# A change to a kernel

A Trainium2 kernel in raw Bass. Each change is traced through the code before it is run; then its result is given, and at the end why.

## The inputs

From the reference program:

~~~python
kernel_name = 'mk_perceiver_d1_seqx_r4_e07e36'
~~~

The reference program's inputs, by name, type and shape:

~~~text
x: float32 [64, 32, 512]
ctx_2048: float32 [64, 257, 512]
itok_BxS_0_1023: int32 [64, 32]
L0_xattn_W_kvc: float32 [512, 128]
L0_xattn_W_dq: float32 [512, 192]
L0_xattn_W_uq: float32 [192, 2048]
L0_xattn_W_qr: float32 [192, 1024]
L0_xattn_W_uk: float32 [128, 2048]
L0_xattn_W_kr: float32 [128, 64]
L0_xattn_W_uv: float32 [128, 2048]
L0_xattn_W_o: float32 [2048, 512]
L0_attn_Wq: float32 [512, 512]
L0_attn_Wk: float32 [512, 512]
L0_attn_Wv: float32 [512, 512]
L0_attn_Wo: float32 [512, 512]
L0_ffn_w_gate: float32 [2048, 512]
L0_ffn_w_up: float32 [2048, 512]
L0_ffn_w_down: float32 [512, 2048]
~~~

## The kernel

This version passes the check below. Parts that the changes do not touch are left out, as marked.

~~~python
from contextlib import ExitStack
import concourse.bass as bass
from concourse import mybir
F32 = mybir.dt.float32
BF16 = mybir.dt.bfloat16
I32 = mybir.dt.int32
ALU = mybir.AluOpType
ACT = mybir.ActivationFunctionType
AX = mybir.AxisListType
P = 128
D = 512
DC = D // P
B, LQ, LK = 64, 32, 257
TB = P // LQ
TILES = B // TB
PAIRS = TILES // 2
H, HD, QC, KVC, R = 16, 128, 192, 128, 64
QC1 = QC - P
LM = LK - 1
KT = LM // P
LOOKBACK = 8
XSCALE = float(1.0 / (HD + R) ** 0.5)
NEG = -float(2 ** 100)
# ... lines 24 to 26 left out
F = 2048
FCH = F // P
MAGIC = float(3 * 2 ** 22)
def after(eng, sem, count):
    if not isinstance(count, int) or count > 0:
        eng.wait_ge(sem, count)
def build(nc, x, ctxT, seg, Wkvc, Wkr2, Wdq, WuqT, WukT, WuvT, Wo, Wqr,
          Sq, Sk, Sv, So, Wffn, tab_k, tab_q, tab_s, tab_i, out):
    with ExitStack() as top:
        def sbt(ctx, name, shape, dt=F32):
            return ctx.enter_context(nc.sbuf_tensor(name, shape, dt))
        x_all = sbt(top, "x_all", [P, TILES, D])
        ident = sbt(top, "ident", [P, P])
# ... lines 40 to 49 left out
def cross_attention(nc, ctx, x_all, ident, wsum, x, ctxT, seg, Wkvc, Wkr2, Wdq, WuqT, WukT, WuvT,
                    Wo, Wqr, Wffn, tab_k, tab_q, tab_i):
    def sb(name, shape, dt=F32):
        return ctx.enter_context(nc.sbuf_tensor(name, shape, dt))
    def sem(name):
        return ctx.enter_context(nc.semaphore(name))
    wkvc = sb("wkvc", [P, DC, KVC])
    wkr = sb("wkr", [P, P])
    wdq = sb("wdq", [P, DC, QC])
# ... lines 59 to 76 left out
    kvr = sb("kvr", [P, 2, KT, KVC])
# ... lines 78 to 80 left out
    dist = sb("dist", [P, LK])
    mask = sb("mask", [P, LK])
# ... lines 83 to 90 left out
    wch = sb("wch", [P, 2, 3, P])
    wpart = sb("wpart", [P, 3, B])
# ... lines 93 to 95 left out
    yt = arena[:, 8192:12288].rearrange("p (u h c) -> p u h c", u=2, h=H)
    pt = arena[:, 12288:13312].rearrange("p (k c) -> p k c", k=KT)
# ... lines 98 to 101 left out
    xn = pr[:].rearrange("p u g k -> p u (g k)")[:, :, 0:D]
    xnt = cx[:, :, 0:D].rearrange("p u (c q) -> p u c q", c=DC)
# ... lines 104 to 106 left out
    veps = sb("veps", [P, 1])
    rstd = sb("rstd", [P, 1])
# ... lines 109 to 115 stand in the diff
        id_set = sem("ident_set")
        bnd = sem("ln_stats")
# ... lines 118 to 120 left out
        xn_s = sem("xn_ready")
# ... lines 122 to 124 left out
        qcc_s = sem("q_latent_copied")
# ... lines 126 to 131 left out
        NBANK = 4
        def copy_product(copy, what, g, i):
            src = ps[:, i % NBANK, :]
            if what == "qn0":
                return copy(wqn0[:, 4 * g:4 * g + 4, :].rearrange("p h c -> p (h c)"), src)
            if what == "qn1":
                return copy(wqn1[:, 4 * g:4 * g + 4, :].rearrange("p h c -> p (h c)"), src[0:QC1, :])
            return copy(wvo[:, g, :], src)
# ... lines 140 to 147 stand in the diff
                sp.dma_start(wo_st, Wo).then_inc(w_in[4], 16)
                sp.dma_start(wkvc[:], Wkvc).then_inc(w_in[5], 16)
                sp.dma_start(wkr[:], Wkr2).then_inc(w_in[5], 16)
                sp.dma_start(wqr0[:], Wqr[0:P, :]).then_inc(w_in[6], 16)
                sp.dma_start(wqr1[:], Wqr[P:QC, :]).then_inc(w_in[6], 16)
                sp.dma_start(tk[:], tab_k).then_inc(k_in, 16)
                sp.dma_start(tq[:], tab_q).then_inc(k_in, 16)
                sp.dma_start(iota[:], tab_i).then_inc(k_in, 16)
                sp.dma_start(seg_i[:], seg).then_inc(k_in, 16)
                sp.wait_ge(k_in, 64)
                sp.wait_ge(w_in[5], 32)
                sp.wait_ge(w_in[6], 32)
# ... lines 160 to 171 left out
            def _(dve):
                dve.wait_ge(x_in, 16)
                def norm_tile(p, u):
                    t = 2 * p + u
                    dve.bn_stats(stats[:], x_all[:, bass.ds(t, 1), :]).then_inc(bnd, 1)
# ... lines 177 to 180 left out
                    dve.tensor_scalar(veps[:], mv[:, 1:2], EPS, None, ALU.add).then_inc(ve_s, 1)
                    if not isinstance(p, int):
                        dve.wait_ge(xt_s, t - 1)
# ... lines 184 to 204 stand in the diff
                        copy_product(dve.tensor_copy, what, g, i).then_inc(prepd_s, 1)
            @block.scalar
            def _(act):
                def turn_copy(p, u):
# ... lines 209 to 212 left out
                    act.copy(xnt[:, u, :, :].rearrange("p c q -> p (c q)"), ps[:, 4 + u, :]).then_inc(xtc_s, 1)
# ... lines 214 to 218 left out
                for i, (what, g) in enumerate(items):
                    if i % 2 == 0:
                        act.wait_ge(prep_s, i + 1)
                        copy_product(act.copy, what, g, i).then_inc(prepa_s, 1)
            @block.tensor
            def _(pe):
                pe.wait_ge(id_set, 1)
                def turn(p, u):
                    t = 2 * p + u
                    pe.wait_ge(xn_s, t + 1)
                    if not isinstance(p, int):
                        pe.wait_ge(xtc_s, t - 1)
                    for c in range(DC):
                        last = pe.transpose(ps[:, 4 + u, c * P:(c + 1) * P], xn[:, u, c * P:(c + 1) * P], ident[:])
# ... lines 233 to 244 stand in the diff
                pe.wait_ge(w_in[0], 16)
                turn(0, 1)
# ... lines 247 to 270 left out
        wc_in = [sem("ffn_chunk_loaded0"), sem("ffn_chunk_loaded1")]
        qcur_s = sem("latent_tile_ready")
        qn_done, qn_cp = sem("qn_done"), sem("qn_copied")
        qr_done, qr_read = sem("qr_done"), sem("qr_read")
# ... lines 275 to 281 left out
        cseg_s, dist_s, mask_s = sem("cseg_ready"), sem("dist_ready"), sem("mask_ready")
# ... lines 283 to 288 left out
        o_done, o_cp = sem("o_done"), sem("o_copied")
        c_done, c_add = sem("out_done"), sem("out_added")
        wpart_s = sem("ffn_chunk_summed")
        wsum_s = sem("ffn_sum_zeroed")
        S = ps[:, 0:2, :].rearrange("p a (g k) -> p (a g) k", g=2)
        R0, R1, R2, R3, R4, CB = (ps[:, 2 + i, :] for i in range(6))
# ... lines 295 to 298 left out
        with nc.Block() as block:
# ... lines 300 to 322 left out
                def pair(p):
                    for s, n, t, j in slots(p):
                        if j == 0 and not (isinstance(p, int) and p == PAIRS - 1):
                            pool.wait_ge(qr_done, 4 * t + 4)
                            take(t + 2, s // 4)
                        if not (isinstance(p, int) and p == PAIRS - 1 and s >= 4):
                            add_rope(n + 4)
# ... lines 330 to 338 left out
            def _(dve):
# ... lines 340 to 360 left out
                def copy_t1(m):
                    dve.wait_ge(t1_done, m + 1)
                    after(dve, o_done, m)
                    dve.tensor_copy(pt[:, 1, :], R2).then_inc(t1_cp, 1)
                def residual(t):
                    dve.wait_ge(c_done, t + 1)
                    dve.tensor_tensor(x_all[:, bass.ds(t, 1), :], CB, x_all[:, bass.ds(t, 1), :], ALU.add).then_inc(c_add, 1)
                def pair(p):
                    first = isinstance(p, int) and p == 0
                    lastp = isinstance(p, int) and p == PAIRS - 1
                    dve.tensor_scalar(cseg[:], seg_i[:, bass.ds(8 * p, 8)], -1.0, float(LOOKBACK // 2), ALU.mult, ALU.add).then_inc(cseg_s, 1)
                    for s, n, t, j in slots(p):
                        u = s % 2
                        dve.wait_ge(kv_done, n + 1)
# ... lines 375 to 388 stand in the diff
                        dve.tensor_tensor(kp_last[:], R1[:, LM:LK], tk[:, LM:LK], ALU.mult).then_inc(kr_read, 1)
                        dve.wait_ge(kr_read, n + 1)
# ... lines 391 to 398 stand in the diff
                        dve.wait_ge(s_done, n + 1)
                        after(dve, t1_done, n - 1)
                        dve.tensor_scalar(smask[:], mask[:, LM:LK], XSCALE, None, ALU.mult)
                        for g in range(4):
                            last = dve.tensor_tensor_reduce(pr[:, u, g, :], S[:, g, :], mask[:, 0:LM], 1.0, 2 * NEG,
                                                            ALU.add, ALU.max, mx[:, g:g + 1])
# ... lines 405 to 410 stand in the diff
                with dve.Fori(1, PAIRS - 1) as p:
                    pair(p)
                pair(PAIRS - 1)
# ... lines 414 to 420 left out
                dve.wait_ge(wpart_s, B)
                dve.tensor_reduce(wsum[:, 0:3], wpart[:], AX.X, ALU.add)
            @block.scalar
            def _(act):
                def copy_qn(a, u, j):
                    act.wait_ge(qn_done, a + 1)
                    act.copy(qn[:, u, :, j, :].rearrange("p b (h q) -> p h b q", h=4),
                             R3.rearrange("p (h b q) -> p h b q", h=4, b=TB)).then_inc(qn_cp, 1)
# ... lines 429 to 432 left out
                def copy_t0(m):
                    act.wait_ge(t0_done, m + 1)
                    after(act, o_done, m)
                    act.copy(pt[:, 0, :], R1).then_inc(t0_cp, 1)
                def copy_o(m, tile, ty, j, u):
# ... lines 438 to 444 stand in the diff
                    lastp = isinstance(p, int) and p == PAIRS - 1
                    for s, n, t, j in slots(p):
                        u = s % 2
                        if s == 0:
                            act.wait_ge(cseg_s, p + 1)
                        after(act, mask_s, n)
                        act.activation(dist[:], iota[:], ACT.Square, bias=cseg[:, s:s + 1]).then_inc(dist_s, 1)
                        if not (lastp and s >= 4):
                            if j == 0:
                                after(act, s_done, 4 * t)
                            copy_qn(n + 4, 1 - s // 4, j)
                        act.wait_ge(kvr_done, n + 1)
                        after(act, o_done, n - 1)
                        act.copy(kvr[:, u, :, :].rearrange("p k c -> p (k c)"), R2[:, 0:KT * KVC]).then_inc(kvr_cp, 1)
                        if not (first and s == 0):
                            copy_t0(n - 1)
                        if not (lastp and s >= 4):
# ... lines 462 to 474 stand in the diff
                pair(0)
                with act.Fori(1, PAIRS - 1) as p:
# ... lines 477 to 481 left out
            def _(pe):
# ... lines 483 to 502 left out
                def out_product(ty, h0, h1):
                    for h in range(h0, h1):
                        last = pe.matmul(CB, yt[:, ty, h, :], wvo[:, h, :], start=(h == 0), stop=(h == H - 1))
                    if h1 == H:
                        last.then_inc(c_done, 1)
                def o_product(m, u):
# ... lines 509 to 515 stand in the diff
                    lastp = isinstance(p, int) and p == PAIRS - 1
                    for s, n, t, j in slots(p):
                        u = s % 2
                        more = not (lastp and s >= 4)
                        nt = 1 - s // 4
                        back = not (first and s == 0)
                        pe.wait_ge(cx_in[u], 64 * p + 16 * (s // 2) + 16)
                        pe.wait_ge(qrt_cp, n + 4 if more else B)
                        after(pe, kvt_s, n)
                        for c in range(DC):
                            last = pe.matmul(R0[:, 0:LK], wkvc[:, c, :], cx[:, u, c * LK:(c + 1) * LK],
                                             start=(c == 0), stop=(c == DC - 1))
                        last.then_inc(kv_done, 1)
                        if more:
# ... lines 530 to 536 stand in the diff
                        after(pe, t0_cp, n - 1)
# ... lines 538 to 540 left out
                        for k in range(KT):
                            last = pe.transpose(R2[:, k * KVC:(k + 1) * KVC], kvt[:, u, k * P:(k + 1) * P], ident[:])
# ... lines 543 to 548 stand in the diff
                        pe.wait_ge(qn_cp, 4 * t + 4)
# ... lines 550 to 560 left out
                        if j in HEADS and not (first and s < 4):
                            if j == 1:
                                pe.wait_ge(o_cp, 4 * t)
# ... lines 564 to 570 stand in the diff
                    if a == 0:
# ... lines 572 to 589 left out
def self_attention(nc, ctx, x_all, ident, wsum, wt, wsc, Sq, Sk, Sv, So, Wffn, tab_s):
    def sb(name, shape, dt=F32):
        return ctx.enter_context(nc.sbuf_tensor(name, shape, dt))
    def sem(name):
        return ctx.enter_context(nc.semaphore(name))
    G = SH // 4
# ... lines 596 to 602 left out
    xn = sb("s_xn", [P, 2, D])
    xnt = sb("s_xnt", [P, DC, P])
# ... lines 605 to 614 left out
    pt = sb("s_pt", [P, G, P])
# ... lines 616 to 625 left out
    set_s = sem("self_constants_set")
    mean_done, mean_cp, mean_c2, mean_s = sem("mean_done"), sem("mean_copied"), sem("mean_clipped"), sem("mean_ready")
    wneg_s, wt_s = sem("ffn_negative_ready"), sem("ffn_ternary_ready")
    bn_s, mv_s, ve_s, rstd_s, xn_s = (sem("s_" + k) for k in ("bn", "mean_var", "var_eps", "rstd", "xn_ready"))
    xt_done, xt_cp = sem("s_xn_turned"), sem("s_xn_turned_copied")
    qk_done, qk_read, qk_sum = sem("s_qk_done"), sem("s_qk_read"), sem("s_qk_added")
    v_done, v_cp = sem("s_v_done"), sem("s_v_copied")
    qt_done, qbd_d, qbd_a = sem("s_q_turned"), sem("s_qbd_dve"), sem("s_qbd_act")
# ... lines 634 to 636 left out
    pt_done, pt_cp = sem("s_probs_turned"), sem("s_probs_turned_copied")
    av_done, ot_d, ot_a = sem("s_values_done"), sem("s_values_dve"), sem("s_values_act")
    y_done, res_s = sem("s_out_done"), sem("s_out_added")
    with ExitStack() as pctx:
        ps = pctx.enter_context(nc.psum_tensor("s_ps", [P, 8, 512], F32))
        XT, QT = ps[:, 0, :], ps[:, 0, :]
# ... lines 643 to 649 stand in the diff
        with nc.Block() as block:
            @block.sync
            def _(sp):
                for w, src in ((wq, Sq), (wk, Sk), (wv, Sv)):
                    sp.dma_start(w[:], src).then_inc(w_in, 16)
                sp.dma_start(ts[:], tab_s).then_inc(w_in, 16)
                sp.dma_start(wo[:], So).then_inc(o_in, 16)
                def load(p):
                    for u, n in steps(p):
                        if not isinstance(p, int):
                            sp.wait_ge(wt_s, n - 1)
                        sp.dma_start(wraw[:, u, :, :], Wffn[:, :, bass.ds(n * D, D)]).then_inc(wr_in[u], 16)
# ... lines 662 to 683 left out
                def pair(p):
                    for u, n in steps(p):
                        if not (isinstance(p, int) and n == 0):
                            scale_probs(n - 1)
                        add_rope(n)
                        if not (isinstance(p, int) and n == TILES - 1):
                            rsqrt(n + 1)
# ... lines 691 to 697 left out
            def _(dve):
# ... lines 699 to 737 left out
                def values(n):
                    dve.wait_ge(av_done, n + 1)
                    after(dve, y_done, n)
                    for h in (0, 1):
                        r = slice(32 * h, 32 * h + 32)
                        last = dve.tensor_copy(ot[r, :, :, :], AV[r, :, :, h, :].rearrange("p b g q -> p g b q"))
                    last.then_inc(ot_d, 1)
# ... lines 745 to 751 left out
                def residual(n):
                    dve.wait_ge(y_done, n + 1)
                    dve.tensor_tensor(x_all[:, bass.ds(n, 1), :], YB, x_all[:, bass.ds(n, 1), :], ALU.add).then_inc(res_s, 1)
# ... lines 755 to 764 left out
                def pair(p):
                    for u, n in steps(p):
                        more = not (isinstance(p, int) and n == TILES - 1)
                        back = not (isinstance(p, int) and n == 0)
                        if back:
                            softmax_back(n - 1)
                        if more:
                            norm_stats(n + 1)
                        rope(n)
                        if more:
                            norm(n + 1, 1 - u)
                        if back:
                            values(n - 1)
                        queries(n)
                        ternary(p, u, n)
                        if back:
                            residual(n - 1)
                        softmax_front(n)
# ... lines 783 to 789 left out
                dve.tensor_scalar(wsc[:], wmean[:], 1.0 / 127.0, None, ALU.mult).then_inc(mean_s, 1)
# ... lines 791 to 795 left out
                softmax_back(TILES - 1)
                values(TILES - 1)
# ... lines 798 to 803 stand in the diff
                    act.copy(pt[:].rearrange("p g q -> p (g q)"), PT).then_inc(pt_cp, 1)
                def values(n):
                    act.wait_ge(av_done, n + 1)
                    after(act, y_done, n)
                    for h in (2, 3):
                        r = slice(32 * h, 32 * h + 32)
                        last = act.copy(ot[r, :, :, :], AV[r, :, :, h, :].rearrange("p b g q -> p g b q"))
                    last.then_inc(ot_a, 1)
# ... lines 812 to 826 stand in the diff
                            r = slice(32 * h, 32 * h + 32)
                            last = act.copy(qbd[r, :, 32 * h:32 * h + 32], QT[r, :].rearrange("p (a q) -> p a q", q=LQ))
# ... lines 829 to 852 stand in the diff
                    after(pe, ot_d, n)
                    after(pe, ot_a, n)
                    for g in range(G):
                        for b in range(TB):
                            r = slice(32 * b, 32 * b + 32)
                            last = pe.matmul(ps[:, 3 + b, g * P:(g + 1) * P], vb[r, u, g * P:(g + 1) * P], pt[r, g, :],
                                             start=True, stop=True)
                    last.then_inc(av_done, 1)
# ... lines 861 to 865 left out
                    last.then_inc(y_done, 1)
# ... lines 867 to 890 stand in the diff
                        last.then_inc(qt_done, 1)
                        after(pe, ot_d, n)
                        after(pe, ot_a, n)
                        for g in range(G):
                            last = pe.transpose(KTB[:, g * P:(g + 1) * P], qk[:, 1, g * P:(g + 1) * P], ident[:])
                        last.then_inc(kt_done, 1)
                        if back:
                            if isinstance(p, int) and n == 1:
                                pe.wait_ge(o_in, 16)
# ... lines 900 to 905 stand in the diff
                            last = pe.matmul(SB[:, a * LQ:(a + 1) * LQ], qbd[:, a, :], kt[:, g, b * LQ:(b + 1) * LQ],
                                             start=True, stop=True)
                        last.then_inc(sc_done, 1)
# ... lines 909 to 918 stand in the diff
def feed_forward(nc, ctx, x_all, ident, wt, wsc, out):
    def sb(name, shape, dt=F32):
        return ctx.enter_context(nc.sbuf_tensor(name, shape, dt))
    def sem(name):
        return ctx.enter_context(nc.semaphore(name))
# ... lines 924 to 929 stand in the diff
    xqt = sb("f_xqt", [P, DC, P], BF16)
    sg = sb("f_sg", [P, 2, D])
    hb = sb("f_h", [P, F])
    hq = sb("f_hq", [P, F], BF16)
    hqt = sb("f_hqt", [P, FCH, P], BF16)
    xm, xm2, xinv, x127 = (sb("f_" + k, [P, 1]) for k in ("xm", "xm2", "xinv", "x127"))
# ... lines 936 to 945 left out
    set_s = sem("f_constants_set")
    idb_s = sem("f_ident_ready")
    bn_s, mv_s, ve_s, rstd_s, xn_s = (sem("f_" + k) for k in ("bn", "mean_var", "var_eps", "rstd", "xn_ready"))
    xm_s, xm2_s, xinv_s, x127_s, xr_s, xq_s = (sem("f_" + k) for k in ("xmax", "xclip", "xinv", "x127", "xrounded", "xq"))
    xt_done, xt_cp = sem("f_x_turned"), sem("f_x_turned_copied")
    g_done, u_done, sg_s, h_s = sem("f_gate_done"), sem("f_up_done"), sem("f_silu_ready"), sem("f_h_ready")
    hm4_s, hm_s, hm2_s, hinv_s, h127_s, hr_s, hq_s = (sem("f_" + k) for k in ("hmax4", "hmax", "hclip", "hinv", "h127", "hrounded", "hq"))
    ht_done, ht_d, ht_a = sem("f_h_turned"), sem("f_h_turned_dve"), sem("f_h_turned_act")
    y_done, res_s, out_s = sem("f_down_done"), sem("f_added"), sem("out_stored")
    with ExitStack() as pctx:
# ... lines 956 to 958 left out
        XT = pctx.enter_context(nc.psum_tensor("f_xt", [P, 2 * D], BF16))
        HT = pctx.enter_context(nc.psum_tensor("f_ht", [P, F], BF16))
# ... lines 961 to 963 left out
        with nc.Block() as block:
            @block.sync
            def _(sp):
                with sp.Fori(0, TILES) as n:
                    sp.wait_ge(res_s, n + 1)
                    sp.dma_start(out[bass.ds(n * P, P), :], x_all[:, bass.ds(n, 1), :].rearrange("p a d -> p (a d)")).then_inc(out_s, 16)
                sp.wait_ge(out_s, 16 * TILES)
            @block.gpsimd
# ... lines 972 to 982 stand in the diff
                    dve.bn_stats(stats[:], x_all[:, bass.ds(n, 1), :]).then_inc(bn_s, 1)
# ... lines 984 to 986 left out
                    dve.wait_ge(mv_s, n + 1)
# ... lines 988 to 993 stand in the diff
                    dve.tensor_reduce(xm[:], xn[:], AX.X, ALU.max, apply_absolute_value=True).then_inc(xm_s, 1)
                def scale_x(n, u):
# ... lines 996 to 998 left out
                    dve.tensor_scalar(gu[:, u, :], wsc[:, 0:2], xm2[:, 0:1], None, ALU.mult)
# ... lines 1000 to 1011 stand in the diff
                    if c == 0:
                        after(dve, hq_s, n)
                    dve.scalar_tensor_tensor(hb[:, c * D:(c + 1) * D], UB[:, c % 2, :], gu[:, u, 1:2], sg[:, c % 2, :],
                                             ALU.mult, ALU.mult).then_inc(h_s, 1)
                    dve.wait_ge(h_s, 4 * n + c + 1)
                    dve.tensor_reduce(hm4[:, c:c + 1], hb[:, c * D:(c + 1) * D], AX.X, ALU.max, apply_absolute_value=True).then_inc(hm4_s, 1)
                def scale_h(n, u):
                    dve.wait_ge(hm4_s, 4 * n + 4)
                    dve.tensor_reduce(hm[:], hm4[:], AX.X, ALU.max).then_inc(hm_s, 1)
# ... lines 1021 to 1026 left out
                    dve.tensor_scalar(h127[:], hinv[:], 127.0, None, ALU.mult).then_inc(h127_s, 1)
                def quantise_h(n):
                    dve.wait_ge(hr_s, n + 1)
                    after(dve, ht_done, n)
                    dve.tensor_scalar(hq[:], hb[:], MAGIC, None, ALU.subtract).then_inc(hq_s, 1)
# ... lines 1032 to 1038 stand in the diff
                                             x_all[:, bass.ds(n, 1), :].rearrange("p a d -> p (a d)"), ALU.mult, ALU.add).then_inc(res_s, 1)
                def pair(p):
                    for u, n in steps(p):
                        more = not (isinstance(p, int) and n == TILES - 1)
                        back = not (isinstance(p, int) and n == 0)
                        if back:
                            quantise_h(n - 1)
                        if more:
                            norm_stats(n + 1)
                        hidden(n, 0, u)
                        if more:
                            norm(n + 1)
                        hidden(n, 1, u)
# ... lines 1052 to 1068 stand in the diff
                pair(PAIRS - 1)
                quantise_h(TILES - 1)
                copy_turned(TILES - 1)
# ... lines 1072 to 1077 stand in the diff
                    act.copy(xqt[:].rearrange("p c q -> p (c q)"), XT[:, 0:D]).then_inc(xt_cp, 1)
# ... lines 1079 to 1098 stand in the diff
                    pair(p)
                pair(PAIRS - 1)
                copy_turned(TILES - 1)
            @block.tensor
            def _(pe):
                def turn_x(n):
                    pe.wait_ge(xq_s, n + 1)
                    after(pe, xt_cp, n)
# ... lines 1107 to 1119 stand in the diff
                    for c in range(FCH):
                        last = pe.matmul(YB[:], hqt[:, c, :], wt[:, 2, c * D:(c + 1) * D], start=(c == 0), stop=(c == FCH - 1))
                    last.then_inc(y_done, 1)
                def pair(p):
# ... lines 1124 to 1129 stand in the diff
                                                 start=(k == 0), stop=(k == DC - 1))
                            last.then_inc(g_done, 1)
                            after(pe, h_s, 4 * n + c - 1)
                            for k in range(DC):
                                last = pe.matmul(UB[:, c % 2, :], xqt[:, k, :], wt[:, 1, k * F + c * D:k * F + (c + 1) * D],
                                                 start=(k == 0), stop=(k == DC - 1))
                            last.then_inc(u_done, 1)
                        if not (isinstance(p, int) and n == TILES - 1):
                            turn_x(n + 1)
                        if not (isinstance(p, int) and n == 0):
                            down(n - 1)
                pe.wait_ge(idb_s, 1)
                turn_x(0)
                pair(0)
# ... lines 1144 to 1149 stand in the diff
    import concourse.bacc as bacc
    from concourse.bass_utils import run_bass_kernel_spmd
# ... lines 1152 to 1198 left out
~~~

## The check

Each version is built for the chip and then run in the instruction-level simulator with its race detector on. The run must end, and the outputs must be finite and agree with the reference within bounds. A version can fail by a data race, a semaphore race, a deadlock, NaN or inf, wrong values, a read of memory that it has not written, or a refusal by the build. The simulator fills memory that was never written with NaN and refuses most reads of bytes that still belong to an earlier tile. The race detector takes semaphore waits and drains, with what follows from them, as order. Queue order serves between TensorE's matmuls and transposes, except in the row-tile case below; on another engine it does not order a compute instruction's write after an earlier compute instruction's read, whatever the distance. It also counts as data races, when nothing orders them, two engines on one PSUM bank and 32-partition quadrant, reads included; two matmuls from different row tiles of one tiling mode into one bank and quadrant; and two Pool instructions in which different Q7 cores both read or both write the same 16 partitions, the cores being counted from each operand's start partition. A wait on an engine's compute instruction covers its earlier compute instructions. Most reads of SBUF or PSUM bytes last written under another tensor's name are refused, padding included.

## Change 1, to the kernel above

~~~diff
--- before.py
+++ after.py
@@ -109,7 +109,7 @@
     power = sb("power", [P, 1])
     with ExitStack() as pctx:
         ps = pctx.enter_context(nc.psum_tensor("ps", [P, 8, 512], F32))
-        x_in = sem("x_loaded")
+        x_in, x_in2 = sem("x_loaded"), sem("x_rest_loaded")
         w_in = [sem(f"weights_loaded{i}") for i in range(8)]
         k_in = sem("tables_loaded")
         pw_set = sem("power_set")
@@ -140,8 +140,9 @@
         with nc.Block() as block:
             @block.sync
             def _(sp):
-                sp.dma_start(x_all[:], x).then_inc(x_in, 16)
+                sp.dma_start(x_all[:, 0:2, :], x[:, 0:2, :]).then_inc(x_in, 16)
                 sp.dma_start(wdq[:], Wdq).then_inc(w_in[0], 16)
+                sp.dma_start(x_all[:, 2:TILES, :], x[:, 2:TILES, :]).then_inc(x_in2, 16)
                 sp.dma_start(wuq_st, WuqT).then_inc(w_in[1], 16)
                 sp.dma_start(wuk_st, WukT).then_inc(w_in[2], 16)
                 sp.dma_start(wuv_st, WuvT).then_inc(w_in[3], 16)
@@ -184,21 +185,21 @@
                     dve.wait_ge(rstd_s, t + 1)
                     dve.tensor_scalar(xn[:, u, :], x_all[:, bass.ds(t, 1), :], mv[:, 0:1], rstd[:, 0:1],
                                       ALU.subtract, ALU.mult).then_inc(xn_s, 1)
-                    if isinstance(p, int) and u == 0:
-                        return
-                    latent_copy(t - 1)
-                def latent_copy(t):
+                    if not isinstance(p, int):
+                        latent_copy(t - 2, u)
+                def latent_copy(t, u):
                     dve.wait_ge(qc_s, t + 1)
-                    b = 6 + (t % 2) if isinstance(t, int) else None
-                    src = ps[:, 6, :]
+                    src = ps[:, 6 + u, :]
                     dve.tensor_copy(qc0[:, bass.ds(t * P, P)], src[:, 0:P])
                     dve.tensor_copy(qc1[:, bass.ds(t * P, P)], src[0:QC1, P:2 * P]).then_inc(qcc_s, 1)
                 norm_tile(0, 0)
                 norm_tile(0, 1)
+                dve.wait_ge(x_in2, 16)
                 with dve.Fori(1, PAIRS) as p:
                     norm_tile(p, 0)
                     norm_tile(p, 1)
-                latent_copy(TILES - 1)
+                latent_copy(TILES - 2, 0)
+                latent_copy(TILES - 1, 1)
                 for i, (what, g) in enumerate(items):
                     if i % 2 == 1:
                         dve.wait_ge(prep_s, i + 1)
@@ -233,12 +234,11 @@
                     last.then_inc(xt_s, 1)
                 def latent(t, u):
                     pe.wait_ge(xtc_s, t + 1)
-                    if not isinstance(t, int) or t:
-                        pe.wait_ge(qcc_s, t)
+                    after(pe, qcc_s, t - 1)
                     for c in range(DC):
-                        pe.matmul(ps[:, 6, 0:P], wdq[:, c, 0:P], xnt[:, u, c, :], start=(c == 0), stop=(c == DC - 1))
+                        pe.matmul(ps[:, 6 + u, 0:P], wdq[:, c, 0:P], xnt[:, u, c, :], start=(c == 0), stop=(c == DC - 1))
                     for c in range(DC):
-                        last = pe.matmul(ps[0:QC1, 6, P:2 * P], wdq[:, c, P:QC], xnt[:, u, c, :],
+                        last = pe.matmul(ps[0:QC1, 6 + u, P:2 * P], wdq[:, c, P:QC], xnt[:, u, c, :],
                                          start=(c == 0), stop=(c == DC - 1))
                     last.then_inc(qc_s, 1)
                 turn(0, 0)
@@ -375,14 +375,9 @@
                         after(dve, o_cp, n - 1)
                         dve.tensor_copy(kvt[:, u, LM:LK], R0[:, LM:LK])
                         dve.tensor_scalar(kvt[:, u, 0:LM], R0[:, 0:LM], R0[:, LM:LK], None, ALU.subtract).then_inc(kvt_s, 1)
-                        if j == 0 and not (first and s <= 4):
-                            residual(t - 2)
                         if not (first and s == 0):
                             total(n - 1)
-                        if not (first and s == 0):
                             scale_probs(n - 1, 1 - u)
-                        dve.wait_ge(dist_s, n + 1)
-                        dve.tensor_scalar(mask[:], dist[:], LOOKBACK ** 2 / 4 + 0.5, NEG, ALU.is_gt, ALU.mult).then_inc(mask_s, 1)
                         dve.wait_ge(kr_done, n + 1)
                         after(dve, s_done, n)
                         dve.scalar_tensor_tensor(kp[:], R1[:, 0:LM], R1[:, LM:LK], tk[:, 0:LM], ALU.add, ALU.mult)
@@ -391,8 +386,8 @@
                         dve.tensor_scalar(kp[:], kp[:], kp_last[:, 0:1], None, ALU.subtract).then_inc(kp_s, 1)
                         if not (lastp and s >= 4):
                             rope(n + 4)
-                        dve.wait_ge(wc_in[u], 64 * p + 16 * (s // 2) + 16)
-                        dve.tensor_reduce(wpart[:, :, bass.ds(n, 1)], wch[:, u, :, :], AX.X, ALU.add, apply_absolute_value=True).then_inc(wpart_s, 1)
+                        dve.wait_ge(dist_s, n + 1)
+                        dve.tensor_scalar(mask[:], dist[:], LOOKBACK ** 2 / 4 + 0.5, NEG, ALU.is_gt, ALU.mult).then_inc(mask_s, 1)
                         if not (first and s == 0):
                             copy_t1(n - 1)
                         dve.wait_ge(mask_s, n + 1)
@@ -405,6 +400,10 @@
                         last.then_inc(s_read, 1)
                         dve.wait_ge(s_read, n + 1)
                         dve.tensor_scalar(nb[:], mx[:], mask[:, LM:LK], -XSCALE, ALU.max, ALU.mult).then_inc(nb_s, 1)
+                        if j == 0 and not (first and s <= 4):
+                            residual(t - 2)
+                        dve.wait_ge(wc_in[u], 64 * p + 16 * (s // 2) + 16)
+                        dve.tensor_reduce(wpart[:, :, bass.ds(n, 1)], wch[:, u, :, :], AX.X, ALU.add, apply_absolute_value=True).then_inc(wpart_s, 1)
                 for a in range(4):
                     rope(a)
                 pair(0)
@@ -438,7 +437,7 @@
                     act.wait_ge(o_done, m + 1)
                     if j == 0:
                         after(act, c_done, tile - 1)
-                    act.activation(yt[:, ty, :, j * LQ:(j + 1) * LQ], R3.rearrange("p (h q) -> p h q", h=H),
+                    act.activation(yt[:, ty, :, j * LQ:(j + 1) * LQ], R4.rearrange("p (h q) -> p h q", h=H),
                                    ACT.Identity, bias=kvt[:, u, LM:LK]).then_inc(o_cp, 1)
                 def pair(p):
                     first = isinstance(p, int) and p == 0
@@ -462,13 +461,13 @@
                             copy_qrt(n + 4, 1 - s // 4, j)
                         act.wait_ge(nb_s, n + 1)
                         for g in range(4):
+                            if g == 2 and j == 0 and not (first and s == 0):
+                                copy_o(n - 1, t - 1, 1 - s // 4, 3, 1 - u)
                             act.activation(pr[:, u, g, :], pr[:, u, g, :], ACT.Exp, bias=nb[:, g:g + 1],
                                            scale=XSCALE, accum_out=rsum[:, g:g + 1])
                         act.activation(e_last[:], nb[:], ACT.Exp, bias=smask[:, 0:1]).then_inc(exp_s, 1)
-                        if not (first and s == 0):
-                            pj = (j - 1) % 4
-                            tile, ty = (t, s // 4) if j else (t - 1, 1 - s // 4)
-                            copy_o(n - 1, tile, ty, pj, 1 - u)
+                        if j:
+                            copy_o(n - 1, t, s // 4, j - 1, 1 - u)
                 for a in range(4):
                     copy_qn(a, 0, a)
                     copy_qrt(a, 0, a)
@@ -509,7 +508,7 @@
                     pe.wait_ge(t0_cp, m + 1)
                     pe.wait_ge(t1_cp, m + 1)
                     for k in range(KT):
-                        last = pe.matmul(R3, kvr[:, u, k, :], pt[:, k, :], start=(k == 0), stop=(k == KT - 1))
+                        last = pe.matmul(R4, kvr[:, u, k, :], pt[:, k, :], start=(k == 0), stop=(k == KT - 1))
                     last.then_inc(o_done, 1)
                 def pair(p):
                     first = isinstance(p, int) and p == 0
@@ -530,7 +529,6 @@
                             if j == 0:
                                 pe.wait_ge(qcur_s, t + 2)
                             pe.wait_ge(qn_cp, n + 4)
-                            after(pe, o_cp, n - 1)
                             qn_product(nt, j)
                         pe.wait_ge(kvt_s, n + 1)
                         after(pe, kr_read, n)
@@ -543,6 +541,7 @@
                         last.then_inc(kvr_done, 1)
                         if more:
                             pe.wait_ge(qr_read, n + 4)
+                            after(pe, o_cp, n - 1)
                             qr_product(nt, j)
                         pe.wait_ge(kp_s, n + 1)
                         after(pe, s_read, n)
@@ -564,7 +563,7 @@
                                 after(pe, c_add, t - 1)
                             out_product(1 - s // 4, *HEADS[j])
                         if back:
-                            pe.wait_ge(qn_cp, n + 5 if more else B)
+                            pe.wait_ge(qr_read, n + 5 if more else B)
                             after(pe, o_cp, n - 1)
                             o_product(n - 1, 1 - u)
                 for a in range(4):
@@ -643,7 +642,7 @@
         QK = ps[:, 1:3, :]
         AV = ps[:, 3:7, :].rearrange("p b (g h q) -> p b g h q", g=G, h=4)
         KTB, YB, SB = ps[:, 3, :], ps[:, 4, :], ps[:, 5, :]
-        PT, V = ps[:, 7, :], ps[:, 7, :]
+        PT, V = ps[:, 7, :], ps[:, 1, :]
         def steps(p):
             for u in range(2):
                 yield u, 2 * p + u
@@ -798,6 +797,10 @@
                 residual(TILES - 1)
             @block.scalar
             def _(act):
+                def tokens(n):
+                    act.wait_ge(xt_done, n + 1)
+                    after(act, v_done, n)
+                    act.copy(xnt[:].rearrange("p c q -> p (c q)"), XT).then_inc(xt_cp, 1)
                 def probs(n):
                     act.wait_ge(pt_done, n + 1)
                     after(act, av_done, n)
@@ -812,15 +815,13 @@
                 def pair(p):
                     for u, n in steps(p):
                         back = not (isinstance(p, int) and n == 0)
-                        act.wait_ge(xt_done, n + 1)
-                        after(act, v_done, n)
-                        act.copy(xnt[:].rearrange("p c q -> p (c q)"), XT).then_inc(xt_cp, 1)
                         if back:
                             probs(n - 1)
-                            values(n - 1)
                         act.wait_ge(v_done, n + 1)
                         after(act, av_done, n - 1)
                         act.copy(vb[:, u, :], V).then_inc(v_cp, 1)
+                        if back:
+                            values(n - 1)
                         act.wait_ge(qt_done, n + 1)
                         after(act, sc_done, n)
                         for h in (2, 3):
@@ -829,24 +830,34 @@
                         last.then_inc(qbd_a, 1)
                         act.wait_ge(kt_done, n + 1)
                         act.copy(kt[:].rearrange("p g q -> p (g q)"), KTB).then_inc(kt_cp, 1)
+                        if not (isinstance(p, int) and n == TILES - 1):
+                            tokens(n + 1)
                         act.wait_ge(sub_s, n + 1)
                         act.activation(pr[:], pr[:], ACT.Exp, scale=SSCALE).then_inc(exp_s, 1)
                 act.wait_ge(set_s, 2)
+                tokens(0)
                 pair(0)
-                with act.Fori(1, PAIRS) as p:
+                with act.Fori(1, PAIRS - 1) as p:
                     pair(p)
+                pair(PAIRS - 1)
                 probs(TILES - 1)
                 values(TILES - 1)
             @block.tensor
             def _(pe):
+                def tokens_turn(n, u):
+                    pe.wait_ge(xn_s, n + 1)
+                    for c in range(DC):
+                        last = pe.transpose(XT[:, c * P:(c + 1) * P], xn[:, u, c * P:(c + 1) * P], ident[:])
+                    last.then_inc(xt_done, 1)
                 def probs_turn(n):
                     pe.wait_ge(pr_s, n + 1)
-                    pe.wait_ge(v_cp, n + 1)
+                    after(pe, pt_cp, n)
                     for g in range(G):
                         last = pe.transpose(PT[:, g * P:(g + 1) * P], pr[:, TB * g:TB * g + TB, :].rearrange("p b k -> p (b k)"), ident[:])
                     last.then_inc(pt_done, 1)
                 def value_product(n, u):
                     pe.wait_ge(pt_cp, n + 1)
+                    pe.wait_ge(v_cp, n + 1)
                     pe.wait_ge(kt_cp, n + 1)
                     after(pe, res_s, n)
                     pe.wait_ge(sc_read, n + 1)
@@ -867,24 +878,22 @@
                 def pair(p):
                     for u, n in steps(p):
                         back = not (isinstance(p, int) and n == 0)
-                        pe.wait_ge(xn_s, n + 1)
-                        after(pe, qbd_d, n)
-                        after(pe, qbd_a, n)
-                        for c in range(DC):
-                            last = pe.transpose(XT[:, c * P:(c + 1) * P], xn[:, u, c * P:(c + 1) * P], ident[:])
-                        last.then_inc(xt_done, 1)
                         pe.wait_ge(xt_cp, n + 1)
                         for i, w in enumerate((wq, wk)):
                             after(pe, qk_read, 2 * n - 1 + i)
+                            if i == 0:
+                                after(pe, v_cp, n)
                             for c in range(DC):
                                 last = pe.matmul(QK[:, i, :], xnt[:, c, :], w[:, c, :], start=(c == 0), stop=(c == DC - 1))
                             last.then_inc(qk_done, 1)
                         if back:
                             probs_turn(n - 1)
-                            value_product(n - 1, 1 - u)
+                        pe.wait_ge(qk_read, 2 * n + 1)
                         for c in range(DC):
                             last = pe.matmul(V, xnt[:, c, :], wv[:, c, :], start=(c == 0), stop=(c == DC - 1))
                         last.then_inc(v_done, 1)
+                        if back:
+                            value_product(n - 1, 1 - u)
                         pe.wait_ge(qk_sum, 2 * n + 2)
                         for g in range(G):
                             last = pe.transpose(QT[:, g * P:(g + 1) * P], qk[:, 0, g * P:(g + 1) * P], ident[:])
@@ -900,6 +909,8 @@
                             out_product(n - 1)
                         pe.wait_ge(qbd_d, n + 1)
                         pe.wait_ge(qbd_a, n + 1)
+                        if not (isinstance(p, int) and n == TILES - 1):
+                            tokens_turn(n + 1, 1 - u)
                         pe.wait_ge(kt_cp, n + 1)
                         for a in range(G * TB):
                             g, b = a // TB, a % TB
@@ -909,10 +920,12 @@
                 pe.wait_ge(set_s, 2)
                 pe.matmul(ps[:, 7, 0:4], ones[:], wsum[:, 0:4], start=True, stop=True).then_inc(mean_done, 1)
                 pe.wait_ge(mean_cp, 1)
+                tokens_turn(0, 0)
                 pe.wait_ge(w_in, 64)
                 pair(0)
-                with pe.Fori(1, PAIRS) as p:
+                with pe.Fori(1, PAIRS - 1) as p:
                     pair(p)
+                pair(PAIRS - 1)
                 probs_turn(TILES - 1)
                 value_product(TILES - 1, 1)
                 out_product(TILES - 1)
@@ -924,6 +937,7 @@
     NCH = F // D
     identb = sb("identb", [P, P], BF16)
     magic = sb("magic", [P, 1])
+    negmagic = sb("negmagic", [P, 1])
     xn = sb("f_xn", [P, D])
     xr = sb("f_xr", [P, D])
     xq = sb("f_xq", [P, D], BF16)
@@ -972,11 +986,18 @@
             def _(pool):
                 pool.tensor_copy(identb[:], ident[:]).then_inc(idb_s, 1)
                 pool.memset(magic[:], MAGIC).then_inc(set_s, 1)
+                pool.memset(negmagic[:], -MAGIC).then_inc(set_s, 1)
                 pool.memset(power[:], -0.5).then_inc(set_s, 1)
-                pool.wait_ge(set_s, 2)
-                with pool.Fori(0, TILES) as n:
+                pool.wait_ge(set_s, 3)
+                def row(n):
                     pool.wait_ge(ve_s, n + 1)
                     pool.tensor_tensor(rstd[:], veps[:], power[:], ALU.pow).then_inc(rstd_s, 1)
+                    pool.wait_ge(xr_s, n + 1)
+                    after(pool, xt_done, n)
+                    pool.tensor_tensor(xq[:], xr[:], negmagic[:].to_broadcast([P, D]), ALU.add).then_inc(xq_s, 1)
+                row(0)
+                with pool.Fori(1, TILES) as n:
+                    row(n)
             @block.vector
             def _(dve):
                 def norm_stats(n):
@@ -988,6 +1009,7 @@
                     dve.tensor_scalar(veps[:], mv[:, 1:2], EPS, None, ALU.add).then_inc(ve_s, 1)
                 def norm(n):
                     dve.wait_ge(rstd_s, n + 1)
+                    after(dve, xr_s, n)
                     dve.tensor_scalar(xn[:], x_all[:, bass.ds(n, 1), :], mv[:, 0:1], rstd[:, 0:1],
                                       ALU.subtract, ALU.mult).then_inc(xn_s, 1)
                     dve.wait_ge(xn_s, n + 1)
@@ -1000,12 +1022,6 @@
                     dve.reciprocal(xinv[:], xm2[:]).then_inc(xinv_s, 1)
                     dve.wait_ge(xinv_s, n + 1)
                     dve.tensor_scalar(x127[:], xinv[:], 127.0, None, ALU.mult).then_inc(x127_s, 1)
-                def quantise_x(n):
-                    dve.wait_ge(x127_s, n + 1)
-                    dve.tensor_scalar(xr[:], xn[:], x127[:, 0:1], MAGIC, ALU.mult, ALU.add).then_inc(xr_s, 1)
-                    dve.wait_ge(xr_s, n + 1)
-                    after(dve, xt_done, n)
-                    dve.tensor_scalar(xq[:], xr[:], MAGIC, None, ALU.subtract).then_inc(xq_s, 1)
                 def hidden(n, c, u):
                     dve.wait_ge(sg_s, 4 * n + c + 1)
                     dve.wait_ge(u_done, 4 * n + c + 1)
@@ -1032,7 +1048,7 @@
                 def copy_turned(n):
                     dve.wait_ge(ht_done, n + 1)
                     after(dve, y_done, n)
-                    dve.tensor_copy(hqt[:, 0:8, :].rearrange("p c q -> p (c q)"), HT[:, 0:8 * P]).then_inc(ht_d, 1)
+                    dve.tensor_copy(hqt[:, 0:6, :].rearrange("p c q -> p (c q)"), HT[:, 0:6 * P]).then_inc(ht_d, 1)
                 def residual(n, u):
                     dve.wait_ge(y_done, n + 1)
                     dve.scalar_tensor_tensor(x_all[:, bass.ds(n, 1), :].rearrange("p a d -> p (a d)"), YB[:], ysc[:, u:u + 1],
@@ -1052,17 +1068,15 @@
                         if more:
                             scale_x(n + 1, 1 - u)
                         hidden(n, 2, u)
-                        if more:
-                            quantise_x(n + 1)
+                        if back:
+                            copy_turned(n - 1)
                         hidden(n, 3, u)
                         scale_h(n, u)
                         if back:
-                            copy_turned(n - 1)
                             residual(n - 1, 1 - u)
                 norm_stats(0)
                 norm(0)
                 scale_x(0, 0)
-                quantise_x(0)
                 pair(0)
                 with dve.Fori(1, PAIRS - 1) as p:
                     pair(p)
@@ -1072,6 +1086,10 @@
                 residual(TILES - 1, 1)
             @block.scalar
             def _(act):
+                def round_x(n):
+                    act.wait_ge(x127_s, n + 1)
+                    after(act, xq_s, n)
+                    act.activation(xr[:], xn[:], ACT.Identity, bias=magic[:, 0:1], scale=x127[:, 0:1]).then_inc(xr_s, 1)
                 def copy_x(n):
                     act.wait_ge(xt_done, n + 1)
                     after(act, u_done, 4 * n)
@@ -1079,20 +1097,23 @@
                 def copy_turned(n):
                     act.wait_ge(ht_done, n + 1)
                     after(act, y_done, n)
-                    act.copy(hqt[:, 8:16, :].rearrange("p c q -> p (c q)"), HT[:, 8 * P:16 * P]).then_inc(ht_a, 1)
+                    act.copy(hqt[:, 6:16, :].rearrange("p c q -> p (c q)"), HT[:, 6 * P:16 * P]).then_inc(ht_a, 1)
                 def pair(p):
                     for u, n in steps(p):
                         for c in range(NCH):
+                            if c == 2 and not (isinstance(p, int) and n == TILES - 1):
+                                round_x(n + 1)
+                            if c == 3 and not (isinstance(p, int) and n == 0):
+                                copy_turned(n - 1)
                             act.wait_ge(g_done, 4 * n + c + 1)
                             after(act, h_s, 4 * n + c - 1)
                             act.activation(sg[:, c % 2, :], GB[:, c % 2, :], ACT.Silu, scale=gu[:, u, 0:1]).then_inc(sg_s, 1)
                         if not (isinstance(p, int) and n == TILES - 1):
                             copy_x(n + 1)
-                        if not (isinstance(p, int) and n == 0):
-                            copy_turned(n - 1)
                         act.wait_ge(h127_s, n + 1)
                         act.activation(hb[:], hb[:], ACT.Identity, bias=magic[:, 0:1], scale=h127[:, 0:1]).then_inc(hr_s, 1)
-                act.wait_ge(set_s, 2)
+                act.wait_ge(set_s, 3)
+                round_x(0)
                 copy_x(0)
                 pair(0)
                 with act.Fori(1, PAIRS - 1) as p:
@@ -1107,13 +1128,14 @@
                     for c in range(DC):
                         last = pe.transpose(XT[:, c * P:(c + 1) * P], xq[:, c * P:(c + 1) * P], identb[:])
                     last.then_inc(xt_done, 1)
-                def down(n):
+                def turn_h(n):
                     pe.wait_ge(hq_s, n + 1)
                     after(pe, ht_d, n)
                     after(pe, ht_a, n)
                     for c in range(FCH):
                         last = pe.transpose(HT[:, c * P:(c + 1) * P], hq[:, c * P:(c + 1) * P], identb[:])
                     last.then_inc(ht_done, 1)
+                def down(n):
                     pe.wait_ge(ht_d, n + 1)
                     pe.wait_ge(ht_a, n + 1)
                     after(pe, res_s, n)
@@ -1124,6 +1146,8 @@
                     for u, n in steps(p):
                         pe.wait_ge(xt_cp, n + 1)
                         for c in range(NCH):
+                            if c == 3 and not (isinstance(p, int) and n == 0):
+                                turn_h(n - 1)
                             after(pe, sg_s, 4 * n + c - 1)
                             for k in range(DC):
                                 last = pe.matmul(GB[:, c % 2, :], xqt[:, k, :], wt[:, 0, k * F + c * D:k * F + (c + 1) * D],
@@ -1144,6 +1168,7 @@
                 with pe.Fori(1, PAIRS - 1) as p:
                     pair(p)
                 pair(PAIRS - 1)
+                turn_h(TILES - 1)
                 down(TILES - 1)
 def kernel(**inputs):
     import numpy as np
~~~

### Trace

1. Inventory, in the order of the diff.
- The x load is split: tiles 0-1 signal `x_in`, the rest signal a new semaphore `x_in2`.
- Query latents alternate banks 6 and 7 (`6 + u`), and the DVE latent copy lags by two tiles.
- On DVE in cross attention, the mask goes after `rope`; `residual` and the `wpart` reduce go after `nb`.
- The O product moves from `R3` (bank 5) to `R4` (bank 6). `copy_o` for j==0 sits in the middle of the exps. The waits `o_cp` and `qr_read` move.
- In self attention `V` goes from bank 7 to bank 1, and token turning is pulled one tile ahead on PE and ACT.
- In the feed forward, x rounding goes to ACT and its subtract to Pool with a new `negmagic`; `set_s` now reaches 3.
- The `hqt` copy split changes from 8/8 chunks to 6/10. `turn_h` is split from `down` and runs before chunk 3.

2. Split load: are tiles read before they land? `norm_tile(0, 0)` and `norm_tile(0, 1)` read tiles 0 and 1, under `x_in` 16. `dve.wait_ge(x_in2, 16)` stands before p=1, which reads tile 2. That is closed.

3. Latent banks: latent(t) reuses the bank of t-2 and waits `after(pe, qcc_s, t - 1)`, which is the copy of t-2. For t=2 the count is 1, copy 0. The copies made are t=0..13 in the loop (p=1..7), then 14 and 15, 16 in all. DVE raises `xn_s` for t before copying t-2, so PE can turn ahead. The PE call order (lines 247 on) is left out, but the older lag of one tile was stricter on DVE. No fault shows.

4. O product in `R4`: can it overwrite query-rope data? At step n PE writes qr(n+4) after `qr_read` n+4 and `after(pe, o_cp, n - 1)`, the copy of O(n-2). Then `o_product(n - 1)` waits `qr_read` n+5, the read of qr(n+4), and `o_cp` n-1. At n=1 these are 6 and 0; in the last four steps the first is B=64. Bank 6 alternates with every handover waited. Bank 5 keeps only qn, guarded by `qn_cp`.

5. Does the early `copy_o` deadlock? At j==0, ACT blocks at g==2 on `o_done` n. PE's o_product(n-1) needs `t0_cp` n (earlier on ACT in this step), `t1_cp` n (DVE `copy_t1(n - 1)`, ahead of the score read) and `qr_read` n+5 (DVE `rope`, also earlier). None needs `exp_s` n+1. For j=1..3 the arguments equal the old ones. With pj=3 at j==0, the `c_done` wait is not taken, as before.

6. Moved DVE pieces: residual(t-2) is now at the end of the j==0 step. PE first needs `c_add` t-1 at the next HEADS step, later than j==0 (`if j == 1`). The mask write of step n follows `total(n - 1)`/`scale_probs`, whose bodies are left out; the reader `dve.wait_ge(mask_s, n + 1)` still follows the write. `wpart` keeps its own load wait. No cycle appears.

7. Self attention, bank 1: QK[:,0](n), then `pe.wait_ge(qk_read, 2 * n + 1)`, the first read of tile n, then V(n), ACT copy `v_cp` n+1, and the next QK[:,0] waits `after(pe, v_cp, n)` at its own n. For n=1 that is 1. The chain closes. PT in bank 7 waits `pt_cp` n, and the mean product was read under `mean_cp`. `value_product` now carries `pe.wait_ge(v_cp, n + 1)` itself.

8. Bank 0 and `xnt`: tokens_turn(n+1) follows `qbd_d` and `qbd_a` n+1, so QT(n) is read. The tokens copy waits `v_done` n+1 for n+1, so QK(n) and V(n) have read `xnt`. Order question: PE needs `xn_s` n+2, which DVE `norm(n + 1, 1 - u)` gives before `queries(n)`. ACT waits `xt_done` before its exp, and PE's turn needs no exp of tile n. Trips 0, a middle one and 15 (skipped by the int test, with Fori now 1..6 and a static pair 7) agree. No deadlock.

9. Feed forward x path: `set_s` receives magic, negmagic and power, three increments; ACT and Pool wait 3. Pool adds SBUF fp32 operands and writes bf16 SBUF, with no PSUM involved; rounded integers up to 127 are exact in bf16. `xr` is guarded by `xq_s`, `xq` by `xt_done`, `xn` by `after(dve, xr_s, n)`. The wait `x127_s` on DVE is gone; does `xinv` lose its order? norm(n+1) waits `xr_s` n+1, raised by an ACT instruction that waited `x127_s` n+1, so the order follows from that. `round_x(n+1)` at c==2 needs scale_x(n+1), which DVE issues before `hidden(n, 2, u)` and which needs only SiLU chunks 0 and 1. That closes.

10. `turn_h(n-1)` before chunk 3: it needs `hq_s` n, from DVE's first act in step n, and the earlier `ht_d` and `ht_a`. DVE `copy_turned` stands before hidden 3 and ACT's before the chunk 3 SiLU, both after chunk 2. Their `y_done` n-1 is from down(n-2), issued in PE's preceding step. There is no cycle.

11. The 6/10 split: which banks are read? `HT` is `[P, F]` BF16, 2048 × 2 = 4096 bytes, two banks. A chunk is 128 × 2 = 256 bytes, so the bank edge is at chunk 8. The old split 0:8 and 8:16 gave DVE the first bank and ACT the second. Now DVE reads `HT[:, 0:6 * P]`, bytes 0..1535, and ACT reads `HT[:, 6 * P:16 * P]`, bytes 1536..4095. Bytes 1536..2047 are in the first bank, the one DVE reads, on all four quadrants.

12. Could the placement save it? The lines for GB, UB and YB are left out, but `XT` is padded to `2 * D` BF16, exactly 2048 bytes, so a bank-sized tensor precedes a two-bank HT. Even with another offset, a 4096-byte tensor cut at 1536 would need the bank edge exactly there, and XT's size does not provide that.

13. Is there an order between the two reads? DVE: `dve.wait_ge(ht_done, n + 1)`, `after(dve, y_done, n)`. ACT: `act.wait_ge(ht_done, n + 1)`, `after(act, y_done, n)`. Neither waits on the other's `ht_a` or `ht_d`; only PE consumes those. At step n=1, DVE comes from hidden(1, 2), which waited `sg_s` 7, an ACT instruction before its copy. ACT comes from SiLU chunk 2, which waits only `h_s` 5, DVE's hidden chunk 0 of that tile, not the copy. So the first copy for tile 0 is unordered, and so is the epilogue copy of tile 15. The Trainium skill's PSUM page says ScalarE and VectorE reads of the same bank and quadrant collide even on disjoint columns, and that colliding readers get wrong data.

14. Weighing: cross attention and self attention close on the printed lines, and no deadlock comes before. The first fault expected is the pair of HT copies sharing the first bank with nothing ordering them. It holds for every tile and does not depend on the schedule, since the detector judges by order. The forecast is a data race on PSUM in the feed forward.

Verdict before the run: it fails with a data race (chance of passing: 4 in 100).

### Result

The version failed with a data race.

~~~text
PsumBankConflict: PSUM bank conflict (core 0): DVE READ(f_ht) and the earlier Activation READ(f_ht) both use PSUM bank 6, partitions 0-31, and nothing orders them: the earlier instruction is Activation instruction #890 and engine DVE is only synchronized with Activation instructions through #889.
Prior Instruction I-5754 : ACT TensorCopy wait:S[f_h_turned]>=1 out=[dt.bfloat16@f_hqt_set+768:[[2048, 128], [1, 1280]]] in=[dt.bfloat16@f_ht_set+768:[[2048, 128], [1, 1280]]]  update:S[f_h_turned_act]++1
Current Instruction I-5424 : DVE TensorCopy wait:S[f_h_turned]>=1 out=[dt.bfloat16@f_hqt_set:[[2048, 128], [1, 768]]] in=[dt.bfloat16@f_ht_set:[[2048, 128], [1, 768]]]  update:S[f_h_turned_dve]++1
~~~

## Trying a fix

Steps 11 and 13 found this: ACT's columns 768 to 2047 and DVE's 0 to 767 of `f_ht` share bank 6, and DVE is synchronized only through Activation #889, not #890. A wait for `ht_d` before ACT's copy supplies the order and keeps the 6/10 split.

~~~diff
--- before.py
+++ after.py
@@ -1098,4 +1098,5 @@
                     act.wait_ge(ht_done, n + 1)
                     after(act, y_done, n)
+                    act.wait_ge(ht_d, n + 1)
                     act.copy(hqt[:, 6:16, :].rearrange("p c q -> p (c q)"), HT[:, 6 * P:16 * P]).then_inc(ht_a, 1)
                 def pair(p):
~~~

ACT now reads `HT` after DVE's copy of the same tile. DVE's next copy follows `turn_h`, which waits for `ht_a`, so both directions and the count of `ht_d` are ordered. The new risk is a deadlock, but DVE's copy needs only SiLU chunk 2 and `hidden(n, 2, u)`, both ahead of ACT's wait; the epilogue agrees. A fault in later tiles or in left-out lines could still show, though the printed handovers close. Chance of passing: 90 in 100.

The patched version passed the check.

The run confirms that the wait for `ht_d` closes the race with the 6/10 split kept; it was not run on a chip. It cures the fault but over-orders: it gives up overlap for chunks 8 to 15 too, though only columns 768 to 1023 of ACT's part share DVE's bank. "needs only SiLU chunk 2 and `hidden(n, 2, u)`" is false: DVE's copy also waits for `ht_done` and `y_done`. ACT waits for the same two counts before its new wait, so they add no cycle.

## Why change 1 failed

The rule is on the Trainium skill's PSUM page and in the check: two engines may not use one bank and 32-partition quadrant at once, reads included, even on disjoint columns. Before the change the cut at `8 * P` put each engine's copy in a bank of its own, so no order was needed. On a chip overlapping reads would do harm: the page reports an error status and mostly wrong data for colliding readers.

The trace in hindsight. The forecast was right. Step 11 decided it with the byte count, and step 13 found that nothing orders the two copies, down to tile 0. Its "waits only `h_s` 5" leaves out `g_done` 7, which PE signals and which does not order the copies either. Step 12 inferred the placement from `XT`'s size because the other PSUM lines are left out; the message's bank settles that.

Step 1 says that the `qr_read` wait moves, but the diff keeps the wait for n+4 and puts a new one for n+5 in place of the `qn_cp` wait. Step 9's "needs only SiLU chunks 0 and 1" is too narrow: `norm(n + 1)`, which precedes `scale_x(n + 1)` on DVE, also waits for Pool's `rstd_s` n+2 and for `xr_s` n+1 from ACT's preceding step. Neither needs `round_x(n + 1)`, so its conclusion stands.

Step 3 counts the latent copies correctly, but its conclusion that no fault shows also depends on the left-out PE calls, and step 6 leaned on left-out lines too. The patched version keeps every part of change 1, so its pass settles in the simulator the doubts left there and the deadlock questions of steps 5, 8, 9 and 10.

To carry over. When a change moves the cut between two engines' accesses to one PSUM tensor, convert the cut to bytes, counted from the start of a bank, and check that it falls on a 2048-byte bank edge, unless waits order the two accesses or they use different 32-partition quadrants.
